# A change to a kernel

A Trainium2 kernel in Tile for eight cores. Each change is traced through the code before it is run; then its result is given, and at the end why.

## The inputs

From the reference program:

~~~python
kernel_name = 'mk_xattn_seq_d2_seqx_r4_68965a'
~~~

The reference program's inputs, by name, type and shape, before any split over the cores:

~~~text
x: bfloat16 [8, 256, 256]
ctx_768: bfloat16 [8, 120, 192]
L0_xattn_W_proj: bfloat16 [192, 256]
L0_xattn_b_proj: bfloat16 [256]
L0_xattn_g_state: bfloat16 [256]
L0_xattn_beta_state: bfloat16 [256]
L0_xattn_g_input: bfloat16 [256]
L0_xattn_beta_input: bfloat16 [256]
L0_xattn_g_out: bfloat16 [256]
L0_xattn_beta_out: bfloat16 [256]
L0_xattn_W_u: bfloat16 [512, 256]
L0_xattn_b_u: bfloat16 [256]
L0_xattn_W_r: bfloat16 [512, 256]
L0_xattn_b_r: bfloat16 [256]
L0_xattn_W_n: bfloat16 [512, 256]
L0_xattn_b_n: bfloat16 [256]
L1_xattn_ln1_g: bfloat16 [256]
L1_xattn_ln1_b: bfloat16 [256]
L1_xattn_a1_Wq: bfloat16 [256, 1024]
L1_xattn_a1_Wk: bfloat16 [256, 1024]
L1_xattn_a1_Wv: bfloat16 [256, 1024]
L1_xattn_a1_Wo: bfloat16 [1024, 256]
L1_xattn_a1_bo: bfloat16 [256]
L1_xattn_ln2_g: bfloat16 [256]
L1_xattn_ln2_b: bfloat16 [256]
L1_xattn_a2_Wq: bfloat16 [256, 1024]
L1_xattn_a2_Wk: bfloat16 [192, 1024]
L1_xattn_a2_Wv: bfloat16 [192, 1024]
L1_xattn_a2_Wo: bfloat16 [1024, 256]
L1_xattn_a2_bo: bfloat16 [256]
L1_xattn_ln3_g: bfloat16 [256]
L1_xattn_ln3_b: bfloat16 [256]
L1_xattn_ff_Wp: bfloat16 [256, 2048]
L1_xattn_ff_bp: bfloat16 [2048]
L1_xattn_ff_Wo: bfloat16 [1024, 256]
L1_xattn_ff_bo: bfloat16 [256]
~~~

## The kernel

This version passes the check below. Lines that stand in the diff are not repeated here, as marked.

~~~python
import concourse.tile as tile
from concourse import bass, mybir
F32 = mybir.dt.float32
BF = mybir.dt.bfloat16
ALU = mybir.AluOpType
ACT = mybir.ActivationFunctionType
AX = mybir.AxisListType
PSUM = bass.MemoryType.PSUM
EPS = 1e-5
ALL = ("core_a", "core_b", "hbm")
def input_shard_spec():
    return {"x": (ALL, None, None), "ctx_768": (ALL, None, None)}
def kernel(tc, ins, outs):
    nc = tc.nc
    out = outs[0]
    v, s, g, pe, sp = nc.vector, nc.scalar, nc.gpsimd, nc.tensor, nc.sync
    E = mybir.EngineType
    from contextlib import ExitStack
# ... lines 19 to 36 stand in the diff
        ctx_sb = sb([120, 192], BF, "ctx_sb")
        wide = sb([128, 512], BF, "wide")
        ident = sb([128, 128], BF, "ident")
        mhalf = sb([128, 1], F32, "mhalf")
        dum = sb([128, 1], F32, "dum")
        vaug = sb([128, 2, 16, 65], BF, "vaug")
        v2aug = sb([128, 16, 65], BF, "v2aug")
        rows = {}
        def rload(eng, name, width=256):
            t = sb([1, width], BF, "r_" + name)
            eng.dma_start(out=t[:], in_=ins[name][:].unsqueeze(0))
            rows[name] = t
        def wload(eng, name, K, N):
            kt = (K + 127) // 128
            t = sb([128, kt, N], BF, "w_" + name)
            p = 128 if K % 128 == 0 else K // 2
            eng.dma_start(out=t[0:p, :, :], in_=ins[name][:, :].rearrange("(k p) n -> p k n", p=p))
            return t
        sp.dma_start(out=ctx_sb[:], in_=ins["ctx_768"][0, :, :])
        s.dma_start(out=x_sb[:], in_=ins["x"][0, :, :].rearrange("(t p) d -> p t d", p=128))
        v.memset(wide[:], 1.0)
        v.memset(mhalf[:], -0.5)
        v.memset(dum[:], 0.0)
        v.memset(vaug[:, :, :, 64:65], 1.0)
        v.memset(v2aug[:, :, 64:65], 1.0)
        Wproj = wload(sp, "L0_xattn_W_proj", 192, 256)
        rload(s, "L0_xattn_b_proj")
        s.activation(out=dum[:], in_=dum[:], func=ACT.Exp)
        g.affine_select(out=ident[:], in_=wide[:, 0:128], pattern=[[-1, 128]], compare_op=ALU.is_equal,
                        fill=0.0, base=0, channel_multiplier=1)
        GS, BS, GI, BI = "L0_xattn_g_state", "L0_xattn_beta_state", "L0_xattn_g_input", "L0_xattn_beta_input"
        BP, BR, BU, BN = "L0_xattn_b_proj", "L0_xattn_b_r", "L0_xattn_b_u", "L0_xattn_b_n"
        GO, BO = "L0_xattn_g_out", "L0_xattn_beta_out"
        G1, B1, G2, B2, G3, B3 = (f"L1_xattn_ln{i}_{c}" for i in (1, 2, 3) for c in "gb")
        OB = ["L1_xattn_a1_bo", "L1_xattn_a2_bo", "L1_xattn_ff_bo"]
        for n in (GS, BS, GI, BI):
            rload(g, n)
        Wr = wload(sp, "L0_xattn_W_r", 512, 256)
        Wu = wload(sp, "L0_xattn_W_u", 512, 256)
        for n in (BR, BU, BN):
            rload(sp, n)
        Wn = wload(sp, "L0_xattn_W_n", 512, 256)
        for n in (GO, BO, G1, B1):
            rload(sp, n)
        W1q = wload(sp, "L1_xattn_a1_Wq", 256, 1024)
        W1k = wload(sp, "L1_xattn_a1_Wk", 256, 1024)
        W2k = wload(sp, "L1_xattn_a2_Wk", 192, 1024)
        W1v = wload(sp, "L1_xattn_a1_Wv", 256, 1024)
        W2v = wload(sp, "L1_xattn_a2_Wv", 192, 1024)
        for n in OB:
            rload(sp, n)
        W1o = wload(sp, "L1_xattn_a1_Wo", 1024, 256)
        for n in (G2, B2, G3, B3):
            rload(sp, n)
        W2q = wload(sp, "L1_xattn_a2_Wq", 256, 1024)
        W2o = wload(sp, "L1_xattn_a2_Wo", 1024, 256)
        rF = sb([16, 128], BF, "rF")
        sp.dma_start(out=rF[:], in_=ins["L1_xattn_ff_bp"][:].rearrange("(r c) -> r c", c=128))
        Wp = wload(sp, "L1_xattn_ff_Wp", 256, 2048)
        Wf = wload(sp, "L1_xattn_ff_Wo", 1024, 256)
        def transpose(dst, src):
            k = src.shape[0]
            pe.transpose(dst, src, ident[0:k, 0:k])
        def warm(n, bank, N=512):
            for _ in range(n):
                pe.matmul(bank[:, 0:N], lhsT=wide[:, 0:128], rhs=wide[:, 0:N], start=True, stop=True)
        def bias_nat(ps, name, start, stop):
            pe.matmul(ps, lhsT=wide[0:1, 0:ps.shape[0]], rhs=rows[name][:], start=start, stop=stop)
        def mkcols(names, ps, key):
            t = sb([128, 2, len(names)], F32, "cols" + key)
            n = len(names)
            for d in range(2):
                for i, name in enumerate(names):
# ... lines 110 to 136 stand in the diff
                                    scalar1=gcol[d], scalar2=bcol[d], op0=ALU.mult, op1=ALU.add)
                else:
                    s.activation(out=dst[:, d, tsl[t]], in_=pss[d][:, 0:128], func=ACT.Identity, scale=gcol[d], bias=bcol[d])
# ... lines 140 to 219 stand in the diff
                    pe.matmul(pR[t][:, tsl[d]], lhsT=Wr[:, k0 + k, tsl[d]], rhs=src[:, k, tsl[t]],
                              start=first and d == 0 and k == 0, stop=not first and d == 1 and k == 1, skip_group_check=True)
            for k in R2:
                pe.matmul(pU[t][:, 0:256], lhsT=src[:, k, tsl[t]], rhs=Wu[:, k0 + k, :], start=first and k == 0,
# ... lines 224 to 254 stand in the diff
        for t in R2:
            w = wp.tile([128, 256], F32, name="w")
# ... lines 257 to 293 stand in the diff
                for k in R2:
                    pe.matmul(ps[:, 256 * w:256 * w + 256], lhsT=W[:, k, 128 * c:128 * c + 128],
                              rhs=hT[:, k, :], start=k == 0, stop=k == 1)
        def proj_ev(eng, j, i, ps):
            src = ps[:].rearrange("p (w n) -> p w n", w=2)
            (v.tensor_copy if eng is v else s.copy)(out=QK[j][:, i, :, :], in_=src)
        def a1_v(t, n, bank):
            ps = bank()
# ... lines 302 to 319 stand in the diff
            pss = [sbank() for b in R2]
            nm = wp.tile([128, 4], F32, name="nm", bufs=3)
            for i in R2:
                for b in R2:
                    pe.matmul(pss[b][:, 256 * i:256 * i + 256], lhsT=QK[j][half[b], i, 0, tsl[t]],
                              rhs=QK[j][half[b], i, 1, :], start=True, stop=True)
            for b in R2:
                v.tensor_reduce(out=nm[:, 2 * b:2 * b + 2], in_=pss[b][:].rearrange("p (i k) -> p i k", i=2),
                                axis=AX.X, op=ALU.max, negate=True)
            dg = wp.tile([128, 4, 128], BF, name="dg", bufs=3)
            g.affine_select(out=dg[:], in_=nm[:].unsqueeze(2).to_broadcast([128, 4, 128]), pattern=[[0, 4], [-1, 128]],
                            compare_op=ALU.is_equal, fill=0.0, base=0, channel_multiplier=1)
            diags[u] = dg
        def a1_P(u):
            t, j = u
            PT = wp.tile([128, 2, 2, 2, 128], BF, name="PT")
# ... lines 336 to 345 stand in the diff
                        n0 = 256 * i + 128 * kt
                        pe.matmul(pss[b][:, n0:n0 + 128], lhsT=QK[j][half[b], i, 1, tsl[kt]], rhs=QK[j][half[b], i, 0, tsl[t]],
                                  start=False, stop=i == 1 and kt == 1, skip_group_check=True)
            for b in R2:
                s.activation(out=PT[:, b, :, :, :], in_=pss[b][:].rearrange("p (i k q) -> p i k q", i=2, k=2),
                             func=ACT.Exp, scale=0.125)
        def normalize(po, o, h0):
            pv = po[:, 0:260].rearrange("p (h e) -> p h e", h=4)
            rc = wp.tile([128, 4], F32, name="rc")
            v.reciprocal(out=rc[:].unsqueeze(2), in_=pv[:, :, 64:65])
            v.tensor_tensor(out=o[:, 64 * h0:64 * h0 + 256].rearrange("p (h e) -> p h e", h=4), in0=pv[:, :, 0:64],
                            in1=rc[:].unsqueeze(2).to_broadcast([128, 4, 64]), op=ALU.mult)
        def a1_O(u):
            t, j = u
            PT = PTs[u]
            po = mbank()
            for i in R2:
                for b in R2:
                    h = 2 * i + b
                    for kt in R2:
                        pe.matmul(po[:, 65 * h:65 * h + 65], lhsT=PT[:, b, i, kt, :], rhs=vaug[:, kt, 4 * j + h, :],
                                  start=kt == 0, stop=kt == 1)
            o = wp.tile([128, 256], BF, name="O")
            normalize(po, o, 0)
            Os[u] = o
        oT = [[sb([128, 8, 128], BF, f"oT{a}{t}") for t in R2] for a in R2]
        def a1_T(u):
            t, j = u
            ps = mbank(BF)
            for i in R2:
                transpose(ps[:, 128 * i:128 * i + 128], Os[u][:, 128 * i:128 * i + 128])
            s.copy(out=oT[0][t][:, 2 * j:2 * j + 2, :], in_=ps[:, 0:256].rearrange("p (a b) -> p a b", a=2))
        def out_proj(a, t, W):
            ps = mbank()
            for c in range(8):
                pe.matmul(ps[:, 0:256], lhsT=oT[a][t][:, c, :], rhs=W[:, c, :], start=c == 0, stop=False)
            bias_nat(ps[:, 0:256], OB[a], False, True)
            v.tensor_tensor(out=X[:, t, :], in0=ps[:, 0:256], in1=X[:, t, :], op=ALU.add)
        h2T = sb([128, 2, 256], BF, "h2T")
        h3T = sb([128, 2, 256], BF, "h3T")
        q2T = [sb([128, 8, 128], BF, f"q2T{t}") for t in R2]
        def a2_q(t, m, eng, bank):
            ps = bank()
            for c in range(4):
                for k in R2:
                    pe.matmul(ps[:, 128 * c:128 * c + 128], lhsT=W2q[:, k, 512 * m + 128 * c:512 * m + 128 * c + 128],
                              rhs=h2T[:, k, tsl[t]], start=k == 0, stop=k == 1)
            dst, src = q2T[t][:, 4 * m:4 * m + 4, :], ps[:].rearrange("p (a b) -> p a b", a=4)
            (v.tensor_copy if eng is v else s.copy)(out=dst, in_=src)
        def a2_S(u):
            t, m = u
            pss = [sbank() for b in R2]
            nm = wp.tile([128, 8], F32, name="nm2", bufs=3)
            for i in range(4):
                for b in R2:
                    pe.matmul(pss[b][:, 128 * i:128 * i + 120], lhsT=q2T[t][half[b], 4 * m + i, :],
                              rhs=k2T[half[b], 4 * m + i, :], start=True, stop=True)
            for b in R2:
                v.tensor_reduce(out=nm[:, 4 * b:4 * b + 4],
                                in_=pss[b][:].rearrange("p (i k) -> p i k", i=4)[:, :, 0:120],
                                axis=AX.X, op=ALU.max, negate=True)
            dg = wp.tile([128, 8, 128], BF, name="dg2", bufs=2)
            for b in R2:
                g.affine_select(out=dg[:, 4 * b:4 * b + 4, :], in_=nm[:, 4 * b:4 * b + 4].unsqueeze(2).to_broadcast([128, 4, 128]),
                                pattern=[[0, 4], [-1, 128]], compare_op=ALU.is_equal, fill=0.0, base=0, channel_multiplier=1)
            diags[u, 2] = dg
        def a2_P(u):
            t, m = u
# ... lines 414 to 422 stand in the diff
                              rhs=q2T[t][half[b], 4 * m + i, :], start=False, stop=i == 3, skip_group_check=True)
            for b in R2:
                s.activation(out=PT[:, b, :, :], in_=pss[b][0:120, :].rearrange("p (i q) -> p i q", i=4),
                             func=ACT.Exp, scale=0.125)
        def a2_O(u):
            t, m = u
            PT = PTs[u, 2]
            o = wp.tile([128, 512], BF, name="O2")
            pos = [mbank() for z in R2]
            for z in R2:
                for h in range(4):
                    i, b = 2 * z + h // 2, h % 2
                    pe.matmul(pos[z][:, 65 * h:65 * h + 65], lhsT=PT[:, b, i, :], rhs=v2aug[0:120, 8 * m + 4 * z + h, :],
                              start=True, stop=True)
            for z in R2:
                normalize(pos[z], o, 4 * z)
            Os[u, 2] = o
        def a2_T(u):
            t, m = u
            ps = mbank(BF)
            for i in range(4):
# ... lines 444 to 526 stand in the diff
        ps = mbank(BF)
        transpose(ps[:, 0:16], rF[:])
        v.tensor_copy(out=bp[:], in_=ps[:, 0:16])
        every = [sb([128, 8, 256], BF, f"every{t}") for t in R2]
        y = [sb([128, 256], BF, f"y{t}") for t in R2]
        aT = {}
        def ff1(t, c2):
            pg, pu = pbank(), pbank()
            for ps, off in ((pg, 8), (pu, 0)):
                for i in R2:
                    c = 2 * c2 + i + off
                    for k in R2:
                        pe.matmul(ps[:, 128 * i:128 * i + 128], lhsT=Wp[:, k, 128 * c:128 * c + 128], rhs=h3T[:, k, tsl[t]],
                                  start=k == 0, stop=k == 1)
            for i in R2:
                c = 2 * c2 + i
                ge = wp.tile([128, 128], BF, name="ge")
                s.activation(out=ge[:], in_=pg[:, 128 * i:128 * i + 128], func=ACT.Gelu, bias=bp[:, c + 8:c + 9])
                aT[t, c] = wp.tile([128, 128], BF, name="aT", bufs=8)
                v.scalar_tensor_tensor(out=aT[t, c][:], in0=pu[:, 128 * i:128 * i + 128], scalar=bp[:, c:c + 1], in1=ge[:],
                                       op0=ALU.add, op1=ALU.mult)
        def ff2(t, acc, c2):
            for c in (2 * c2, 2 * c2 + 1):
                pe.matmul(acc[:, 0:256], lhsT=aT[t, c][:], rhs=Wf[:, c, :], start=c == 0, stop=False)
        def ff_end(cc, t, acc):
            bias_nat(acc[:, 0:256], OB[2], False, True)
            v.tensor_tensor(out=y[t][:], in0=acc[:, 0:256], in1=X[:, t, :], op=ALU.add)
            cc.remote_dma_broadcast_einops(every[t][:], y[t][:], remote_sem=cc.sems[t], repeat="R p f -> S p R f")
        def ff_out(cc, t):
            cc.wait_inc(cc.sems[t], 16, acquire=[every[t][:]])
            sp.dma_start(out=out[:, tsl[t], :].rearrange("b p d -> p b d"), in_=every[t][:])
        with tc.collective(replica_groups=[list(range(8))], shared_outs=[e[:] for e in every], sems=2) as cc:
            acc = [sbank() for t in R2]
            ff1(0, 0)
# ... lines 561 to 573 stand in the diff
            ff_end(cc, 0, acc[0])
            for c2 in range(1, 4):
                ff1(1, c2)
                ff2(1, acc[1], c2 - 1)
            ff2(1, acc[1], 3)
            ff_end(cc, 1, acc[1])
            for t in R2:
                ff_out(cc, t)
~~~

## The check

Each version is built for the chip and then run in the instruction-level simulator with its race detector on. The run must end, and the outputs must be finite and agree with the reference within bounds. A version can fail by a data race, a semaphore race, a deadlock, NaN or inf, wrong values, a read of memory that it has not written, or a refusal by the build. The simulator fills memory that was never written with NaN and refuses most reads of bytes that still belong to an earlier tile. Tile gives a tile its slot at its first write; tiles of one tag take their slots in the order in which the code first writes them, while other ready work may be reordered; a deadlock over slots is found when the kernel is built.

## Change 1, to the kernel above

~~~diff
--- before.py
+++ after.py
@@ -19,18 +19,18 @@
     with ExitStack() as ctx:
         cp = ctx.enter_context(tc.tile_pool(name="const", bufs=1))
         wp = ctx.enter_context(tc.tile_pool(name="work", bufs=2))
-        pS = ctx.enter_context(tc.tile_pool(name="pS", bufs=2, space=PSUM))
-        pP = ctx.enter_context(tc.tile_pool(name="pP", bufs=4, space=PSUM))
-        pM = ctx.enter_context(tc.tile_pool(name="pM", bufs=2, space=PSUM))
         ctx.enter_context(tc.manual_schedule(engines={E.PE, E.Pool, E.SP, E.Activation, E.DVE}))
         def sb(shape, dt, name):
             return cp.tile(shape, dt, name=name)
+        pools = {}
+        def lbank(tag, dt=F32):
+            return pools["L"].tile([128, 512], dt, name="L" + tag, tag=tag)
         def sbank(dt=F32):
-            return pS.tile([128, 512], dt, name="S", tag="S")
+            return pools["S"].tile([128, 512], dt, name="S", tag="S")
         def pbank(dt=F32):
-            return pP.tile([128, 512], dt, name="P", tag="P")
+            return pools["P"].tile([128, 512], dt, name="P", tag="P")
         def mbank(dt=F32):
-            return pM.tile([128, 512], dt, name="M", tag="M")
+            return pools["M"].tile([128, 512], dt, name="M", tag="M")
         tsl = [slice(0, 128), slice(128, 256)]
         half = [slice(0, 64), slice(64, 128)]
         x_sb = sb([128, 2, 256], BF, "x_sb")
@@ -110,27 +110,27 @@
                     pe.matmul(ps[:, n * d + i:n * d + i + 1], lhsT=rows[name][0:1, tsl[d]], rhs=wide[0:1, 0:1], start=True, stop=True)
             v.tensor_copy(out=t[:], in_=ps[:, 0:2 * n].rearrange("p (a b) -> p a b", a=2))
             return lambda i: [t[:, d, i:i + 1] for d in range(2)]
-        def ln_stats(src, name, extra=None):
-            st = wp.tile([128, 6], F32, name="st_" + name)
-            mv = wp.tile([128, 2], F32, name="mv_" + name)
-            ve = wp.tile([128, 1], F32, name="ve_" + name)
-            rstd = wp.tile([128, 1], F32, name="rs_" + name)
-            v.bn_stats(out=st[:], in_=src)
-            v.bn_aggr(out=mv[:], in_=st[:])
-            if extra is None or isinstance(extra, float):
-                v.tensor_scalar(out=ve[:], in0=mv[:, 1:2], scalar1=extra or EPS, scalar2=None, op0=ALU.add)
-            else:
-                v.scalar_tensor_tensor(out=ve[:], in0=extra, scalar=EPS, in1=mv[:, 1:2], op0=ALU.mult, op1=ALU.add)
-            g.tensor_tensor(out=rstd[:], in0=ve[:], in1=mhalf[:], op=ALU.pow)
+        stt = sb([128, 8, 9], F32, "stt")
+        v.memset(stt[:], 0.0)
+        for i, e in enumerate((EPS, EPS, EPS, EPS, 4 * EPS, 4 * EPS, EPS, EPS)):
+            v.memset(stt[:, i, 8:9], 256.0 * e)
+        def bn(src, i):
+            v.bn_stats(out=stt[:, i, 0:6], in_=src)
+        def rs(i):
+            mv = wp.tile([128, 2], F32, name="mv", bufs=8)
+            rstd = wp.tile([128, 1], F32, name="rstd", bufs=8)
+            v.bn_aggr(out=mv[:], in_=stt[:, i, :])
+            g.tensor_tensor(out=rstd[:], in0=mv[:, 1:2], in1=mhalf[:], op=ALU.pow)
             return mv, rstd
         def ln_apply(eng, src, mv, rstd, name):
             hat = wp.tile([128, 256], BF, name="hat_" + name)
             eng.tensor_scalar(out=hat[:], in0=src, scalar1=mv[:, 0:1], scalar2=rstd[:], op0=ALU.subtract, op1=ALU.mult)
             return hat
-        def hat_T(dst, t, hat, gcol, bcol, bank, split=True):
-            pss = [bank(BF) for d in range(2)]
+        def hat_mm(hat, banks):
             for d in range(2):
-                transpose(pss[d][:, 0:128], hat[:, 128 * d:128 * d + 128])
+                transpose(banks[d][:, 0:128], hat[:, 128 * d:128 * d + 128])
+            return banks
+        def hat_ev(dst, t, pss, gcol, bcol, split=True):
             for d in range(2):
                 if d == 0 and split:
                     v.tensor_scalar(out=dst[:, d, tsl[t]], in0=pss[d][:, 0:128],
@@ -140,80 +140,81 @@
         X = sb([128, 2, 256], F32, "X")
         hT = sb([128, 2, 256], BF, "hT")
         R2 = range(2)
-        wb = sbank()
-        warm(5, wb)
+        lctx = ExitStack()
+        pools["L"] = lctx.enter_context(tc.tile_pool(name="pL", bufs=2, space=PSUM))
+        k2T = sb([128, 8, 120], BF, "k2T")
+        wb = lbank("N")
+        warm(3, wb)
         ctxT = sb([96, 2, 120], BF, "ctxT")
-        pc = mbank(BF)
+        pc = lbank("T", BF)
         for d in R2:
             transpose(pc[0:96, 120 * d:120 * d + 120], ctx_sb[:, 96 * d:96 * d + 96])
         v.tensor_copy(out=ctxT[:], in_=pc[0:96, 0:240].rearrange("p (a b) -> p a b", a=2))
         xT = sb([128, 2, 256], BF, "xT")
         for t in R2:
-            ps = sbank(BF) if t else mbank(BF)
+            ps = lbank("T" if t else "U", BF)
             for d in R2:
                 transpose(ps[:, 128 * d:128 * d + 128], x_sb[:, t, 128 * d:128 * d + 128])
             s.activation(out=xT[:, :, tsl[t]], in_=ps[:, 0:256].rearrange("p (a b) -> p a b", a=2), func=ACT.Copy, scale=1.0 / 16.0)
+        for t in R2:
+            bn(x_sb[:, t, :], t)
+        pstat = [rs(t) for t in R2]
         tokT = sb([128, 2, 120], BF, "tokT")
-        pst = [pbank() for d in R2]
+        pst = [lbank("R") for d in R2]
         for d in R2:
             for k in R2:
                 pe.matmul(pst[d][:, 0:120], lhsT=Wproj[0:96, k, tsl[d]], rhs=ctxT[:, k, :], start=k == 0, stop=k == 1)
-        cb_p = mkcols([BP], pbank(), "P")
+        cb_p = mkcols([BP], lbank("U"), "P")
+        v.tensor_scalar(out=tokT[:, 0, :], in0=pst[0][:, 0:120], scalar1=cb_p(0)[0], scalar2=None, op0=ALU.add)
+        s.activation(out=tokT[:, 1, :], in_=pst[1][:, 0:120], func=ACT.Identity, bias=cb_p(0)[1])
         tok = sb([120, 256], BF, "tok")
-        psk = pbank()
+        psk = lbank("U")
         for k in R2:
             pe.matmul(psk[0:120, 0:256], lhsT=ctxT[:, k, :], rhs=Wproj[0:96, k, :], start=k == 0, stop=False)
         bias_nat(psk[0:120, 0:256], BP, False, True)
-        pstat = []
-        v.tensor_scalar(out=tokT[:, 0, :], in0=pst[0][:, 0:120], scalar1=cb_p(0)[0], scalar2=None, op0=ALU.add)
-        s.activation(out=tokT[:, 1, :], in_=pst[1][:, 0:120], func=ACT.Identity, bias=cb_p(0)[1])
-        s.copy(out=tok[:], in_=psk[0:120, 0:256])
-        for t in R2:
-            pstat.append(ln_stats(x_sb[:, t, :], f"ps{t}"))
-        psc = [sbank() for t in R2]
+        psc = [lbank("N") for t in R2]
         for t in R2:
             for d in R2:
                 pe.matmul(psc[t][:, 0:120], lhsT=xT[:, d, tsl[t]], rhs=tokT[:, d, :], start=d == 0, stop=d == 1)
-        P0s, sms, phat = [], [], []
+        s.copy(out=tok[:], in_=psk[0:120, 0:256])
+        P0s, sms, ngs = [], [], []
         for t in R2:
             ng = wp.tile([128, 1], F32, name="ng0")
             v.tensor_reduce(out=ng[:], in_=psc[t][:, 0:120], axis=AX.X, op=ALU.max, negate=True)
+            ngs.append(ng)
+        for t in R2:
             P0 = wp.tile([128, 120], BF, name="P0")
             sm = wp.tile([128, 1], F32, name="sm0")
-            s.activation(out=P0[:], in_=psc[t][:, 0:120], func=ACT.Exp, bias=ng[:], accum_out=sm[:])
+            s.activation(out=P0[:], in_=psc[t][:, 0:120], func=ACT.Exp, bias=ngs[t][:], accum_out=sm[:])
             P0s.append(P0)
             sms.append(sm)
-        for t in R2:
-            phat.append(ln_apply(v, x_sb[:, t, :], *pstat[t], f"ps{t}"))
-        wb = mbank()
-        ca = mkcols([GS, BS, GI, BI], wb, "A")
+        phat = [ln_apply(v, x_sb[:, t, :], *pstat[t], f"ps{t}") for t in R2]
         P0T = sb([120, 256], BF, "P0T")
         psnT = sb([128, 2, 256], BF, "psnT")
         innT = sb([128, 2, 256], BF, "innT")
         rps = sb([128, 2, 256], BF, "rps")
-        exs, pts, prs = [], [], []
-        for t in R2:
-            pts.append(mbank(BF))
+        ca_b = lbank("U")
+        ca = mkcols([GS, BS, GI, BI], ca_b, "A")
+        pts = [lbank("T", BF) for t in R2]
+        for t in R2:
             transpose(pts[t][0:120, 0:128], P0s[t][:])
+        prs = [lbank("N") for t in R2]
+        for t in R2:
             v.tensor_copy(out=P0T[:, tsl[t]], in_=pts[t][0:120, 0:128])
-            ex = wp.tile([128, 1], F32, name="ex0")
-            g.tensor_tensor(out=ex[:], in0=sms[t][:], in1=sms[t][:], op=ALU.mult)
-            exs.append(ex)
-        for t in R2:
-            pr = sbank()
-            prs.append(pr)
-            pe.matmul(pr[:, 0:256], lhsT=P0T[:, tsl[t]], rhs=tok[:], start=True, stop=True)
-        istat = [ln_stats(prs[t][:, 0:256], f"in{t}", exs[t][:]) for t in R2]
-        for t in R2:
-            ps = mbank(BF)
+            v.tensor_scalar(out=stt[:, 2 + t, 8:9], in0=sms[t][:], scalar1=sms[t][:], scalar2=256.0 * EPS, op0=ALU.mult, op1=ALU.mult)
+        for t in R2:
+            pe.matmul(prs[t][:, 0:256], lhsT=P0T[:, tsl[t]], rhs=tok[:], start=True, stop=True)
+        php = [lbank("T", BF) for t in R2]
+        for t in R2:
             for d in R2:
-                transpose(ps[:, 128 * d:128 * d + 128], phat[t][:, 128 * d:128 * d + 128])
+                transpose(php[t][:, 128 * d:128 * d + 128], phat[t][:, 128 * d:128 * d + 128])
             for d in R2:
-                s.activation(out=psnT[:, d, tsl[t]], in_=ps[:, 128 * d:128 * d + 128], func=ACT.Identity, scale=ca(0)[d], bias=ca(1)[d])
-        pR = [None] * 2
-        pU = [None] * 2
-        for t in R2:
-            pR[t], pU[t] = pbank(), pbank()
+                s.activation(out=psnT[:, d, tsl[t]], in_=php[t][:, 128 * d:128 * d + 128], func=ACT.Identity, scale=ca(0)[d], bias=ca(1)[d])
+        for t in R2:
+            bn(prs[t][:, 0:256], 2 + t)
+        istat = [rs(2 + t) for t in R2]
+        pR = [lbank("R") for t in R2]
+        pU = [lbank("U") for t in R2]
         def gates(t, src, k0, first):
             for d in R2:
                 for k in R2:
@@ -224,31 +225,35 @@
                           stop=not first and k == 1)
         for t in R2:
             gates(t, psnT, 0, True)
+        ihat = [ln_apply(v, prs[t][:, 0:256], *istat[t], f"in{t}") for t in R2]
+        Wnh = sb([128, 2, 256], BF, "Wnh")
+        g.tensor_scalar(out=Wnh[:], in0=Wn[:, 0:2, :], scalar1=0.5, scalar2=0.0, op0=ALU.mult, op1=ALU.add)
         for t in R2:
             for d in R2:
                 pe.matmul(pR[t][:, tsl[d]], lhsT=rows[BR][0:1, tsl[d]], rhs=wide[0:1, 0:128], start=False, stop=False, skip_group_check=True)
             bias_nat(pU[t][:, 0:256], BU, False, False)
-        Wnh = sb([128, 2, 256], BF, "Wnh")
-        g.tensor_scalar(out=Wnh[:], in0=Wn[:, 0:2, :], scalar1=0.5, scalar2=0.0, op0=ALU.mult, op1=ALU.add)
-        ihat = [ln_apply(v, prs[t][:, 0:256], *istat[t], f"in{t}") for t in R2]
-        pN = []
-        for t in R2:
-            hat_T(innT, t, ihat[t], ca(2), ca(3), mbank)
+        ih = [hat_mm(ihat[t], [lbank("T", BF) for d in R2]) for t in R2]
+        for t in R2:
+            hat_ev(innT, t, ih[t], ca(2), ca(3))
+        for t in R2:
             gates(t, innT, 2, False)
-        for t in R2:
-            pN.append(sbank())
+        pN = [lbank("N") for t in R2]
+        for t in R2:
             bias_nat(pN[t][:, 0:256], BN, True, False)
             for k in R2:
                 pe.matmul(pN[t][:, 0:256], lhsT=innT[:, k, tsl[t]], rhs=Wn[:, 2 + k, :], start=False, stop=False)
-        us, ws = [], []
+        us, ws, rts, cds = [], [], [], []
         for t in R2:
             rt = wp.tile([128, 256], BF, name="rt")
             s.activation(out=rt[:], in_=pR[t][:, 0:256], func=ACT.Tanh, scale=0.5)
+            rts.append(rt)
+        for t in R2:
             u = wp.tile([128, 256], F32, name="u")
             s.activation(out=u[:], in_=pU[t][:, 0:256], func=ACT.Tanh, scale=0.5)
-            v.scalar_tensor_tensor(out=rps[:, :, tsl[t]], in0=rt[:].rearrange("p (a b) -> p a b", a=2), scalar=1.0,
+            us.append(u)
+        for t in R2:
+            v.scalar_tensor_tensor(out=rps[:, :, tsl[t]], in0=rts[t][:].rearrange("p (a b) -> p a b", a=2), scalar=1.0,
                                    in1=psnT[:, :, tsl[t]], op0=ALU.add, op1=ALU.mult)
-            us.append(u)
         for t in R2:
             for k in R2:
                 pe.matmul(pN[t][:, 0:256], lhsT=rps[:, k, tsl[t]], rhs=Wnh[:, k, :], start=False, stop=k == 1)
@@ -257,37 +262,53 @@
             v.scalar_tensor_tensor(out=w[:], in0=us[t][:], scalar=-1.0, in1=x_sb[:, t, :], op0=ALU.add, op1=ALU.mult)
             ws.append(w)
         gb = sb([128, 2, 256], F32, "gb")
-        ps = pbank()
-        bias_nat(ps[:, 0:256], GO, True, True)
-        bias_nat(ps[:, 256:512], BO, True, True)
-        cds = []
+        pgb = lbank("T")
+        bias_nat(pgb[:, 0:256], GO, True, True)
+        bias_nat(pgb[:, 256:512], BO, True, True)
         for t in R2:
             cd = wp.tile([128, 256], F32, name="cd")
             s.activation(out=cd[:], in_=pN[t][:, 0:256], func=ACT.Tanh)
             cds.append(cd)
-        s.copy(out=gb[:], in_=ps[:].rearrange("p (a b) -> p a b", a=2))
-        c1 = mkcols([G1, B1], mbank(), "1")
-        ostat = []
+        s.copy(out=gb[:], in_=pgb[:].rearrange("p (a b) -> p a b", a=2))
+        c1 = mkcols([G1, B1], lbank("T"), "1")
+        for c0 in (0, 4):
+            ps = lbank("R")
+            for i in range(4):
+                for k in R2:
+                    pe.matmul(ps[:, 120 * i:120 * i + 120], lhsT=W2k[0:96, k, 128 * (c0 + i):128 * (c0 + i) + 128],
+                              rhs=ctxT[:, k, :], start=k == 0, stop=k == 1)
+            s.copy(out=k2T[:, c0:c0 + 4, :], in_=ps[:, 0:480].rearrange("p (a b) -> p a b", a=4))
+        for n in R2:
+            ps = lbank("U")
+            for k in R2:
+                pe.matmul(ps[0:120, :], lhsT=ctxT[:, k, :], rhs=W2v[0:96, k, 512 * n:512 * n + 512], start=k == 0, stop=k == 1)
+            s.copy(out=v2aug[0:120, 8 * n:8 * n + 8, 0:64], in_=ps[0:120, :].rearrange("p (h e) -> p h e", h=8))
         for t in R2:
             v.scalar_tensor_tensor(out=cds[t][:], in0=us[t][:], scalar=1.0, in1=cds[t][:], op0=ALU.add, op1=ALU.mult)
+        for t in R2:
             v.tensor_tensor(out=cds[t][:], in0=cds[t][:], in1=ws[t][:], op=ALU.subtract)
-            ostat.append(ln_stats(cds[t][:], f"o{t}", 4 * EPS))
-        lstat, lhat = [], []
-        for t in R2:
-            mv, rstd = ostat[t]
-            v.scalar_tensor_tensor(out=cds[t][:], in0=cds[t][:], scalar=mv[:, 0:1], in1=gb[:, 0, :], op0=ALU.subtract, op1=ALU.mult)
-            v.scalar_tensor_tensor(out=X[:, t, :], in0=cds[t][:], scalar=rstd[:], in1=gb[:, 1, :], op0=ALU.mult, op1=ALU.add)
-            lstat.append(ln_stats(X[:, t, :], f"l1{t}"))
-        for t in R2:
-            lhat.append(ln_apply(v, X[:, t, :], *lstat[t], f"l1{t}"))
+        for t in R2:
+            bn(cds[t][:], 4 + t)
+        ostat = [rs(4 + t) for t in R2]
+        for t in R2:
+            v.scalar_tensor_tensor(out=cds[t][:], in0=cds[t][:], scalar=ostat[t][0][:, 0:1], in1=gb[:, 0, :],
+                                   op0=ALU.subtract, op1=ALU.mult)
+        for t in R2:
+            v.scalar_tensor_tensor(out=X[:, t, :], in0=cds[t][:], scalar=ostat[t][1][:], in1=gb[:, 1, :], op0=ALU.mult, op1=ALU.add)
+        for t in R2:
+            bn(X[:, t, :], 6 + t)
+        lstat = [rs(6 + t) for t in R2]
+        lhat = [ln_apply(v, X[:, t, :], *lstat[t], f"l1{t}") for t in R2]
+        wb = lbank("N")
+        warm(8, wb)
+        hm = [hat_mm(lhat[t], [lbank("T" if t == 0 else "N", BF) for d in R2]) for t in R2]
+        for t in R2:
+            hat_ev(hT, t, hm[t], c1(0), c1(1))
+        lctx.close()
+        pools["S"] = ctx.enter_context(tc.tile_pool(name="pS", bufs=2, space=PSUM))
+        pools["P"] = ctx.enter_context(tc.tile_pool(name="pP", bufs=3, space=PSUM))
+        pools["M"] = ctx.enter_context(tc.tile_pool(name="pM", bufs=3, space=PSUM))
         QK = [sb([128, 2, 2, 256], BF, f"QK{j}") for j in range(4)]
-        k2T = sb([128, 8, 120], BF, "k2T")
-        def proj_mm(j, i, t, ps):
-            c = 2 * j + i
-            for w, W in enumerate((W1q, W1k)):
-                for k in R2:
-                    pe.matmul(ps[:, 256 * w + 128 * t:256 * w + 128 * t + 128], lhsT=W[:, k, 128 * c:128 * c + 128],
-                              rhs=hT[:, k, tsl[t]], start=k == 0, stop=k == 1)
         def proj_mm2(j, i, ps):
             c = 2 * j + i
             for w, W in enumerate((W1q, W1k)):
@@ -302,18 +323,6 @@
             for k in R2:
                 pe.matmul(ps[:], lhsT=hT[:, k, tsl[t]], rhs=W1v[:, k, 512 * n:512 * n + 512], start=k == 0, stop=k == 1)
             s.copy(out=vaug[:, t, 8 * n:8 * n + 8, 0:64], in_=ps[:].rearrange("p (h e) -> p h e", h=8))
-        def k2_part(c0, bank):
-            ps = bank()
-            for i in range(4):
-                for k in R2:
-                    pe.matmul(ps[:, 120 * i:120 * i + 120], lhsT=W2k[0:96, k, 128 * (c0 + i):128 * (c0 + i) + 128],
-                              rhs=ctxT[:, k, :], start=k == 0, stop=k == 1)
-            s.copy(out=k2T[:, c0:c0 + 4, :], in_=ps[:, 0:480].rearrange("p (a b) -> p a b", a=4))
-        def v2_part(n, bank):
-            ps = bank()
-            for k in R2:
-                pe.matmul(ps[0:120, :], lhsT=ctxT[:, k, :], rhs=W2v[0:96, k, 512 * n:512 * n + 512], start=k == 0, stop=k == 1)
-            s.copy(out=v2aug[0:120, 8 * n:8 * n + 8, 0:64], in_=ps[0:120, :].rearrange("p (h e) -> p h e", h=8))
         diags, PTs, Os = {}, {}, {}
         def a1_S(u):
             t, j = u
@@ -336,10 +345,10 @@
             PTs[u] = PT
             dg = diags[u]
             pss = [pbank() for b in R2]
-            for b in R2:
-                pe.matmul(pss[b][:].rearrange("p (i k q) -> p i k q", i=2, k=2), lhsT=wide[:, 0:128],
-                          rhs=dg[:, 2 * b:2 * b + 2, :].unsqueeze(2).to_broadcast([128, 2, 2, 128]), start=True, stop=False,
-                          skip_group_check=True)
+            for n, (r, b) in enumerate(((0, 0), (1, 1), (1, 0), (0, 1))):
+                pe.matmul(pss[b][:].rearrange("p (i k q) -> p i k q", i=2, k=2)[:, :, :, half[r]], lhsT=wide[half[r], 0:128],
+                          rhs=dg[half[r], 2 * b:2 * b + 2, half[r]].unsqueeze(2).to_broadcast([64, 2, 2, 64]), start=n < 2,
+                          stop=False, skip_group_check=True)
             for i in R2:
                 for kt in R2:
                     for b in R2:
@@ -414,9 +423,9 @@
             PT = wp.tile([120, 2, 4, 128], BF, name="PT2")
             PTs[u, 2] = PT
             pss = [pbank() for b in R2]
-            for b in R2:
-                pe.matmul(pss[b][0:120, :].rearrange("p (i q) -> p i q", i=4), lhsT=wide[:, 0:120],
-                          rhs=diags[u, 2][:, 4 * b:4 * b + 4, :], start=True, stop=False, skip_group_check=True)
+            for n, (r, b) in enumerate(((0, 0), (1, 1), (1, 0), (0, 1))):
+                pe.matmul(pss[b][0:120, :].rearrange("p (i q) -> p i q", i=4)[:, :, half[r]], lhsT=wide[half[r], 0:120],
+                          rhs=diags[u, 2][half[r], 4 * b:4 * b + 4, half[r]], start=n < 2, stop=False, skip_group_check=True)
             for i in range(4):
                 for b in R2:
                     pe.matmul(pss[b][0:120, 128 * i:128 * i + 128], lhsT=k2T[half[b], 4 * m + i, :],
@@ -444,83 +453,78 @@
                 transpose(ps[:, 128 * i:128 * i + 128], Os[u, 2][:, 128 * i:128 * i + 128])
             s.copy(out=oT[1][t][:, 4 * m:4 * m + 4, :], in_=ps[:].rearrange("p (a b) -> p a b", a=4))
         U = [(t, j) for t in R2 for j in range(4)]
-        k2_part(0, pbank)
-        k2_part(4, pbank)
-        wb = pbank()
-        warm(6, wb)
-        hat_T(hT, 0, lhat[0], c1(0), c1(1), mbank)
-        pj = [[pbank() for i in R2] for j in R2]
-        for j in R2:
-            for i in R2:
-                proj_mm(j, i, 0, pj[j][i])
-        hat_T(hT, 1, lhat[1], c1(0), c1(1), mbank)
-        for j in R2:
-            for i in R2:
-                proj_mm(j, i, 1, pj[j][i])
-                proj_ev(s if i else v, j, i, pj[j][i])
+        def proj(j, bank, engs):
+            pj = [bank() for i in R2]
+            for i in R2:
+                proj_mm2(j, i, pj[i])
+            for i in R2:
+                proj_ev(engs[i], j, i, pj[i])
+        for i in (2, 3):
+            v.memset(stt[:, i, 8:9], 256.0 * EPS)
+        def ln_a(t, i):
+            bn(X[:, t, :], i)
+            return rs(i)
+        proj(0, mbank, (v, s))
+        proj(1, pbank, (v, s))
+        a1_S(U[0])
         a1_v(0, 0, mbank)
-        a1_S(U[0])
         a1_v(1, 0, mbank)
         a1_S(U[1])
-        c23 = None
         for k in range(8):
             if k < 2:
-                ps2 = [mbank() for i in R2]
-                for i in R2:
-                    proj_mm2(k + 2, i, ps2[i])
-                    proj_ev(s if i else v, k + 2, i, ps2[i])
+                proj(k + 2, mbank, (v, s))
             a1_P(U[k])
+            if k >= 1:
+                a1_O(U[k - 1])
             if k + 2 < 8:
                 a1_S(U[k + 2])
-            if k >= 1:
-                a1_O(U[k - 1])
             if k >= 2:
                 a1_T(U[k - 2])
             if k == 1:
                 a1_v(0, 1, mbank)
                 a1_v(1, 1, mbank)
-            if k == 3:
-                v2_part(0, mbank)
+            if k == 4:
                 c23 = mkcols([G2, B2, G3, B3], mbank(), "23")
-            if k == 4:
-                v2_part(1, mbank)
             if k == 5:
                 out_proj(0, 0, W1o)
-                st = ln_stats(X[:, 0, :], "l20")
-                hat = ln_apply(g, X[:, 0, :], *st, "l20")
+                st = ln_a(0, 0)
             if k == 6:
-                hat_T(h2T, 0, hat, c23(0), c23(1), mbank, split=False)
+                hat = ln_apply(v, X[:, 0, :], *st, "l20")
             if k == 7:
+                hm = hat_mm(hat, [mbank(BF) for d in R2])
+                hat_ev(h2T, 0, hm, c23(0), c23(1))
                 a2_q(0, 0, v, sbank)
                 a2_q(0, 1, s, sbank)
         V = [(t, m) for t in R2 for m in R2]
+        a1_O(U[7])
         a2_S(V[0])
-        a1_O(U[7])
         a1_T(U[6])
-        a2_S(V[1])
         a1_T(U[7])
         out_proj(0, 1, W1o)
-        st = ln_stats(X[:, 1, :], "l21")
+        st = ln_a(1, 1)
+        a2_S(V[1])
         a2_P(V[0])
         hat = ln_apply(v, X[:, 1, :], *st, "l21")
-        hat_T(h2T, 1, hat, c23(0), c23(1), mbank)
+        a2_O(V[0])
+        hm = hat_mm(hat, [mbank(BF) for d in R2])
+        hat_ev(h2T, 1, hm, c23(0), c23(1))
         a2_P(V[1])
-        a2_O(V[0])
         a2_q(1, 0, v, sbank)
         a2_q(1, 1, s, sbank)
         a2_T(V[0])
         a2_S(V[2])
         a2_O(V[1])
+        a2_T(V[1])
         a2_P(V[2])
-        a2_T(V[1])
         a2_S(V[3])
         out_proj(1, 0, W2o)
-        st = ln_stats(X[:, 0, :], "l30")
+        st = ln_a(0, 2)
         a2_O(V[2])
+        hat = ln_apply(v, X[:, 0, :], *st, "l30")
         a2_P(V[3])
         s.activation(out=dum[:], in_=dum[:], func=ACT.Gelu)
-        hat = ln_apply(v, X[:, 0, :], *st, "l30")
-        hat_T(h3T, 0, hat, c23(2), c23(3), mbank)
+        hm = hat_mm(hat, [mbank(BF) for d in R2])
+        hat_ev(h3T, 0, hm, c23(2), c23(3))
         a2_T(V[2])
         a2_O(V[3])
         bp = sb([128, 16], F32, "bp")
@@ -561,13 +565,14 @@
             a2_T(V[3])
             ff1(0, 1)
             out_proj(1, 1, W2o)
-            st = ln_stats(X[:, 1, :], "l31")
+            st = ln_a(1, 3)
             ff2(0, acc[0], 0)
             ff1(0, 2)
             hat = ln_apply(v, X[:, 1, :], *st, "l31")
             ff2(0, acc[0], 1)
             ff1(0, 3)
-            hat_T(h3T, 1, hat, c23(2), c23(3), mbank)
+            hm = hat_mm(hat, [mbank(BF) for d in R2])
+            hat_ev(h3T, 1, hm, c23(2), c23(3))
             ff2(0, acc[0], 2)
             ff1(1, 0)
             ff2(0, acc[0], 3)
~~~

### Trace

1. Hunks in order.
- Pools: fixed pS/pP/pM (2+4+2 banks) give way to `lbank(tag)` on pL, later to S, P, M.
- Statistics: `ln_stats` becomes `bn`/`rs` over `stt` [128, 8, 9]; `hat_T` splits into `hat_mm` and `hat_ev`.
- Layer 0: tags N, T, U, R; `ih` takes four T tiles; k2T and v2aug are filled early.
- `lctx.close()`, then pS 2, pP 3, pM 3; `proj_mm`, `k2_part` and `v2_part` go.
- `a1_P` and `a2_P`: the seed matmul becomes four K=64 matmuls.
- Main schedule and tail: reordered calls, and `c23` is made at k == 4.

2. Bank count. `tile_pool(name="pL", bufs=2, space=PSUM)` carries tags N, T, U, R: 4 × 2 = 8 banks. After the close, 2 + 3 + 3 = 8. A [128, 512] F32 tile is 2 KiB and a BF one is padded to a bank. All 8 banks are used in both phases and none is exceeded, since `lctx.close()` stands before the three new `enter_context` lines. No `lbank` call follows the close: `c23` uses `mbank()`.

3. Tag N by hand: N1 warm, N2/N3 psc, N4/N5 prs, N6/N7 pN, N8 warm, N9/N10 the t=1 transposes. N4 needs N2 free; its readers are the max reduction and `func=ACT.Exp`, both feeding P0s, which precedes prs. N6 needs N4 free; its last reader is `ihat`, upstream of innT and so of the gates before pN. N8 needs the `cd` Tanh, already written. N10 needs only the warm matmuls. No cycle.

4. Tags U and R. U1 xT t0, U2 cb_p, U3 psk, U4 ca_b, U5/U6 pU, U7/U8 v2. U5 waits on `s.copy(out=tok[:]...)`, earlier on ScalarE than the Exps. U7 waits on the `u` Tanh. R1/R2 pst, R3/R4 pR, R5/R6 k2: R5 waits on the `rt` Tanh. Every awaited reader stands earlier in the code.

5. Tag T: T1 pc, T2 xT t1, T3/T4 pts, T5/T6 php, T7..T10 `ih`, T11 pgb, T12 c1, T13/T14. Does `ih = [hat_mm(ihat[t], [lbank("T", BF) for d in R2]) for t in R2]` deadlock? Four tiles are written over two slots before either `hat_ev` is traced. TensorE writes T7, T8 and then wants T9, which needs T7 released. T7's reader is the d=0 `v.tensor_scalar` of `hat_ev(innT, 0, ...)`; it needs T7 and columns from ca, nothing from T9. On VectorE it follows the `ihat` operations, already done for t=0 and independent of T9. T8's reader is a ScalarE activation on the same terms, and T10 waits for it. The dependence is TensorE on VectorE/ScalarE with no edge back, so it is a stall and not a cycle, provided the scheduler lets the other engines' ready work go ahead, as the check describes.

6. `stt`. `v.memset(stt[:], 0.0)` writes all 72 columns before any read; then column 8 of each row takes 256·e. `bn` fills 0:6 and `bn_aggr` reads nine values: two filled groups plus (0, 0, 256·e). If a group is count, mean, summed square deviation, the total is M2 + 256·e over 256 elements, so var + e. Rows 2 and 3 get sm·sm·256·EPS, matching the old `extra * EPS + var`; rows 4, 5 get 4·EPS as before. Both rows return to 256·EPS through `for i in (2, 3)` before `ln_a(0, 2)` and `ln_a(1, 3)`. Rows 0 and 1 were never altered. The Trainium skill does not say how an aggregate treats a count of zero; a per-group division would give NaN. That stays a residual risk.

7. Operands of the new statistics lines. `tensor_scalar` takes a pointer scalar `sms[t][:]` fp32 and an immediate; both inputs are SBUF from partition 0. The pow on GpSimd reads `mv` and `mhalf`, both SBUF. `mv` and `rstd` have 8 buffers for 12 uses; the ninth reuses pstat's, long consumed by `phat`.

8. Seed in `a1_P`. The order is (r,b) = (0,0), (1,1), (1,0), (0,1), `start=n < 2`. Bank b=0: the first matmul clears the bank's bits and writes q 0..63; the third, without start, finds q 64..127 clear and overwrites. Bank b=1 mirrors this. Dropping the other 64 rows is exact since `dg` is diagonal: column q is nonzero only at partition q. Later score matmuls add on set bits. Shapes: output [128,2,2,64], moving [64,2,2,64], 256 columns. `a2_P` is the same with 120 output rows and [64,4,64].

9. Could those matmuls collide? The PSUM page of the Trainium skill warns that two unordered TensorE writes from different row tiles of one tiling mode into one bank and quadrant raise an error, and Tile does not guard it. Here row tiles 0 and 64 both write bank b. Matmuls start and finish in program order. The first two run together on different banks. The third needs rows 64..127, held by the second, which started after the first; so the first has streamed before the third enters. The fourth follows the third in start order, behind the second. The next score matmul, rows 0..63 into bank 0, must follow the fourth on those rows, hence is behind the third. The alternation keeps concurrent pairs on different banks. A detector that demanded an explicit wait would object, so some risk remains.

10. Main loop slots. P has 3: `proj(1, pbank)` P1/P2, k=0 takes P3/P4, k=1 P5/P6; each waits on an evacuation or Exp written earlier. M: two for each proj, one for each call of a1_v, a1_O, `a1_T`, `mkcols` and `out_proj`, two for `hat_mm`, with earlier readers. At k=4, PT 4 needs PT 2, read by `a1_O(U[2])` at k=3; dg 6 needs dg 3, consumed at k=3; O of U3 needs U1, transposed at k=3. At k=7, `a1_O(U[6])` needs O4 gone, transposed at k=6; afterwards `a1_O(U[7])` needs O5, transposed at k=7.

11. Data order. QK[2] and QK[3] are made at k=0 and 1 before `a1_S(U[2])` and `a1_S(U[3])`. The second vaug half comes at k=1 and is first needed by `a1_O(U[2])` at k=3. At k=5 `a1_T(U[3])` precedes `out_proj(0, 0, W1o)`. k2T and v2aug are filled in layer 0, and `c23` at k=4 precedes `hat_ev` at k=7.

12. Tail. dg2 has 2: V2's follows `a2_P(V[0])`, V3's follows `a2_P(V[1])`. PT2 of V2 follows `a2_O(V[0])`, of V3 `a2_O(V[1])`. O2 of V2 follows `a2_T(V[0])`, of V3 `a2_T(V[1])`. `a2_q(1, ...)` precedes `a2_S(V[2])`. `ff1` uses two of three P banks with earlier readers, and the two accumulators get S slots at first write.

13. Weighing. No certain fault was found. The riskiest new access is the pair of row tiles in one bank in `a1_P`, closed by the order `((0, 0), (1, 1), (1, 0), (0, 1))` with `start=n < 2`. After it come the zero-count group in `bn_aggr` and the four T tiles over two slots, closed by the independent `hat_ev` reads. The forecast is that the version passes, with a PSUM conflict report as the likeliest way to be wrong.

Verdict before the run: it passes the check (chance of passing: 75 in 100).

### Result

The version failed with a data race.

~~~text
concourse.bass_interp.WorkerRaceCondition: Worker process crashed during simulation: 1 (exit code 1), 2 (exit code 1), 3 (exit code 1), 4 (exit code 1), 5 (exit code 1), 6 (exit code 1), 7 (exit code 1), 8 (exit code 1)
Worker 1 raised bass_rust.PsumBankConflict: PSUM bank conflict (core 0): PE WRITE(P_584) and the earlier PE WRITE(P_584) both use PSUM bank 3, partitions 0-31, and nothing orders them: the earlier instruction is PE instruction #314 and engine PE is only synchronized with PE instructions through #284. PSUM collision: two Tensor Engine matmuls from different row tiles (stationary operands at SBUF partitions 0 and 64, tiling mode 64x128) write the same PSUM bank quadrant (partitions 0-127 and 0-127) without ordering. The PE array runs different row tiles of one tiling mode concurrently; on trn2 t [cut]
Prior Instruction I-586 :  PE Matmult wait:S[Pool_88]>=11 out=[dt.float32@P_584_set:[[512, 128], [128, 4], [1, 64]]] in=[dt.bfloat16@dg_550_set:[[512, 64], [128, 2], [0, 2], [1, 64]], dt.bfloat16@wide_104_set:[[512, 64], [1, 128]]] start_tensor_calc=True stop_tensor_calc=False tile_size=(64, 128) tile_position=(0, 0) ldweights=False  layer=timed_kernel
Current Instruction I-588 :  PE Matmult out=[dt.float32@P_584_set+64:[[512, 128], [128, 4], [1, 64]]] in=[dt.bfloat16@dg_550_set+32832:[[512, 64], [128, 2], [0, 2], [1, 64]], dt.bfloat16@wide_104_set+32768:[[512, 64], [1, 128]]] start_tensor_calc=False stop_tensor_calc=False tile_size=(64, 128) tile_position=(64, 0) ldweights=False  layer=timed_kernel
Prior Instruction Traceback:
File "kernel.py", line 476, in kernel
a1_P(U[k])
File "kernel.py", line 349, in a1_P
pe.matmul(pss[b][:].rearrange("p (i k q) -> p i k q", i=2, k=2)[:, :, :, half[r]], lhsT=wide[half[r], 0:128],
~~~

## Trying a fix

The message sets two seed matmuls of `a1_P` against each other. I-586 is (r, b) = (0, 0): `wide[half[0], 0:128]` at tile_position (0, 0), output at the start of P_584. I-588 is (1, 0): position (64, 0), output P_584+64. Both write bank 3. The earlier is PE #314, while PE is synchronized only through #284. The explanation is cut after "on trn2 t". The list `((0, 0), (1, 1), (1, 0), (0, 1))` with `half[r]` set it off: program order is not the ordering required between row tiles. The score matmuls read `half[b]`, so any seed with r != b also conflicts with them. `a2_P` repeats the slip. Without a wait or an explicit drain between the row tiles, each bank needs a seed without a second 64-row tile; swapping the order cannot give that, since each bank needs both halves of the diagonal. One 128-row seed per bank does.

~~~diff
--- before.py
+++ after.py
@@ -346,8 +346,8 @@
             dg = diags[u]
             pss = [pbank() for b in R2]
-            for n, (r, b) in enumerate(((0, 0), (1, 1), (1, 0), (0, 1))):
-                pe.matmul(pss[b][:].rearrange("p (i k q) -> p i k q", i=2, k=2)[:, :, :, half[r]], lhsT=wide[half[r], 0:128],
-                          rhs=dg[half[r], 2 * b:2 * b + 2, half[r]].unsqueeze(2).to_broadcast([64, 2, 2, 64]), start=n < 2,
-                          stop=False, skip_group_check=True)
+            for b in R2:
+                pe.matmul(pss[b][:].rearrange("p (i k q) -> p i k q", i=2, k=2), lhsT=wide[:, 0:128],
+                          rhs=dg[:, 2 * b:2 * b + 2, :].unsqueeze(2).to_broadcast([128, 2, 2, 128]), start=True, stop=False,
+                          skip_group_check=True)
             for i in R2:
                 for kt in R2:
@@ -424,7 +424,7 @@
             PTs[u, 2] = PT
             pss = [pbank() for b in R2]
-            for n, (r, b) in enumerate(((0, 0), (1, 1), (1, 0), (0, 1))):
-                pe.matmul(pss[b][0:120, :].rearrange("p (i q) -> p i q", i=4)[:, :, half[r]], lhsT=wide[half[r], 0:120],
-                          rhs=diags[u, 2][half[r], 4 * b:4 * b + 4, half[r]], start=n < 2, stop=False, skip_group_check=True)
+            for b in R2:
+                pe.matmul(pss[b][0:120, :].rearrange("p (i q) -> p i q", i=4), lhsT=wide[:, 0:120],
+                          rhs=diags[u, 2][:, 4 * b:4 * b + 4, :], start=True, stop=False, skip_group_check=True)
             for i in range(4):
                 for b in R2:
~~~

Within a use of a P bank, one 128-row seed comes first, then score matmuls from the single row tile `half[b]`, as in the version that passed. A reused slot waits for its Exp. The seed fills 512 columns, one bank, and no tile is added. The run stopped early in the main loop, so a later race or a wrong aggregate from the zero-count group in `stt` may still show; neither has evidence in the message, so a pass is likelier. Chance of passing: 86 in 100.

The patched version passed the check.

The pass confirms that full-height seeds in `a1_P` and `a2_P` leave no reported conflict. The patched version was not run on a chip. It cures the fault: one half-height row tile writes each bank. It gives up the row-split seeds and keeps the rest of the change. No run tested the `a2_P` hunk alone. The forecast's "A reused slot waits for its Exp" is too narrow: slots used by `proj(1, pbank, (v, s))` wait for the copies in `proj_ev`.

## Why change 1 failed

The deciding rule is in the PSUM page of the Trainium skill: writes from different row tiles of one tiling mode into one bank and quadrant need synchronization by software. Disjoint columns do not lift it. Before the change, `lhsT=wide[:, 0:128]` spanned all rows, so `half[b]` gave each bank its one half-height tile.

The hazard is real on trn2: the PSUM page measured collisions from four fp32 columns up, and 256 are written here. No run on a chip tested whether the writes of this alternating order overlap.

The trace in hindsight. Step 9 found the warning and the pair, then closed it with "so the first has streamed before the third enters". That took program order, plus the second matmul's hold on rows 64..127, as enough. The step had itself noted that Tile does not guard the rule and that a detector asking for a wait "would object", yet step 13 still forecast a pass. The same argument wrongly closed the two seeds of bank 1, and the (1,0) seed with the first score matmul on rows 0..63 in bank 0. The (0,1) seed with the scores of rows 64..127 in bank 1 was not weighed at all. Nor was the same pairing in `a2_P`, which step 8 had called the same.

The code showed it: `half[r]` selects the row tile, `pss[b]` the bank, and each `b` appears with both values of `r`.

The zero-count group and the four tag T tiles over two slots stayed in the patched version, which passed.

To carry over. When a full-height matmul is split by contraction rows, list for every PSUM bank which row tiles write it; two half-height tiles in one bank and quadrant need a real ordering, and alternating the issue order does not provide one that the check accepts.
